# A change to a kernel

A Trainium2 kernel in raw Bass. Each change is traced through the code before it is run; then its result is given, and at the end why.

## The inputs

From the reference program:

~~~python
kernel_name = 'mk_adaln_d1_jaxref_r8_3aa023'
~~~

The reference program's inputs, by name, type and shape:

~~~text
L0_attn_x: float32 [4, 1024, 256]
L0_attn_Wk: float32 [256, 256]
L0_attn_bk: float32 [256]
L0_attn_Wv: float32 [256, 256]
L0_attn_bv: float32 [256]
L0_attn_Wr: float32 [256, 256]
L0_attn_br: float32 [256]
L0_attn_Wo: float32 [256, 256]
L0_attn_bo: float32 [256]
L0_attn_tmk: float32 [1, 1, 256]
L0_attn_tmv: float32 [1, 1, 256]
L0_attn_tmr: float32 [1, 1, 256]
L0_attn_time_decay: float32 [256]
L0_attn_time_first: float32 [256]
L0_ffn_gate_w: float32 [8, 256]
L0_ffn_Wg: float32 [8, 256, 64]
L0_ffn_Wu: float32 [8, 256, 64]
L0_ffn_Wd: float32 [8, 64, 256]
L0_ffn_sWg: float32 [256, 128]
L0_ffn_sWu: float32 [256, 128]
L0_ffn_sWd: float32 [128, 256]
L0_c: float32 [4, 256]
L0_wmod: float32 [256, 1536]
~~~

## The kernel

This version passes the check below. Parts that the changes do not touch are left out, as marked.

~~~python
from collections import namedtuple
from contextlib import ExitStack
import concourse.bass as bass
from concourse import mybir
ALU = mybir.AluOpType
ACT = mybir.ActivationFunctionType
AX = mybir.AxisListType
F32 = mybir.dt.float32
F32R = mybir.dt.float32r
P = 128
B, T, H = 4, 1024, 256
KH = H // P
CH = 512
TT = CH // P
NC = B * T // CH
E, M = 8, 64
NP = E * M // P
# ... lines 18 to 20 left out
K, V, R, O = range(4)
NROWS = 18
EXP_SET = "natural_log_exp_and_others"
SILU_SET = "silu_and_others"
Chunk = namedtuple("Chunk", "n batch half")
def chunk(n):
    return Chunk(n, n // 2, n % 2) if 0 <= n < NC else None
# ... lines 28 to 32 left out
def adaln_rwkv_moe(nc, x, Wk, bk, Wv, bv, Wr, br, Wo, bo, tmk, tmv, tmr, time_decay, time_first,
# ... lines 34 to 36 left out
    with ExitStack() as ctx:
        def sb(name, shape, dt=F32):
            return ctx.enter_context(nc.sbuf_tensor(name, shape, dt))
        def sem(name):
            return ctx.enter_context(nc.semaphore(name))
        ident = sb("ident", [P, P])
# ... lines 43 to 52 left out
        half_br = sb("half_br", [P, KH])
# ... lines 54 to 58 left out
        WT = sb("WT", [P, 4, KH, H])
# ... lines 60 to 70 left out
        sgm = sb("sgm", [P, KH, CH])
        state = sb("state", [P, 3, KH, CH + 1])
        arg = sb("arg", [P, 4, KH, CH])
        ev = sb("ev", [P, KH, CH])
        tmp = sb("tmp", [P, KH, CH])
        oT = sb("oT", [P, KH, CH])
        yT = sb("yT", [P, KH, CH])
# ... lines 78 to 100 left out
        rw = num
        mm = [ctx.enter_context(nc.psum_tensor(f"mm{i}", [P, CH], F32)) for i in range(4)]
        yo = [ctx.enter_context(nc.psum_tensor(f"yo{i}", [P, CH], F32)) for i in range(2)]
        tp = ctx.enter_context(nc.psum_tensor("tp", [P, CH], F32))
        cb = ctx.enter_context(nc.psum_tensor("cb", [P, CH], F32))
        comb_bank = {1: cb, 2: cb, 3: cb, 4: tp}
        UP_BANK = (0, 1, 2, 3, 0, 3, 0, 1, 2, 0)
        PROJECT_BANK = (1, 2, 3, 1, 2, 3)
# ... lines 109 to 125 left out
        norm1, norm2 = Norm("n1"), Norm("n2")
# ... lines 127 to 134 left out
        modc_mm, modc_done, gates_step, gates_done = (
            sem(n) for n in ("modc_mm", "modc_done", "gates_step", "gates_done"))
        w_turned, wt_done, wo_done, gwt_done = sem("w_turned"), sem("wt_done"), sem("wo_done"), sem("gwt_done")
# ... lines 138 to 142 left out
        kvr_mm = sem("kvr_mm")
# ... lines 144 to 148 left out
        exp_done = sem("exp_done")
        ev_done = sem("ev_done")
        bb_done = sem("bb_done")
        aa_done = sem("aa_done")
        part_done = sem("part_done")
# ... lines 154 to 158 left out
        sgm_done = sem("sgm_done")
        rw_done = sem("rw_done")
        attn_mm = sem("attn_mm")
        oT_done = sem("oT_done")
        attn_turned = sem("attn_turned")
        x1_done = sem("x1_done")
# ... lines 165 to 178 left out
        act_done = sem("act_done")
        down_mm = sem("down_mm")
        yT_done = sem("yT_done")
        down_turned = sem("down_turned")
        x2_done = sem("x2_done")
# ... lines 184 to 187 left out
        ROUTE_STEPS = 18
# ... lines 189 to 194 left out
        def _(sp):
# ... lines 196 to 226 left out
            last = chunk(NC - 1)
# ... lines 228 to 235 left out
        def _(pool):
# ... lines 237 to 251 left out
            def rstd(norm, c):
                direct = norm is norm1 and c.n == 0
                step = 3 * c.n - (2 if norm is norm1 and c.n else 0)
# ... lines 255 to 276 left out
        def _(ac):
            def normalise(norm, src, c):
                ac.wait_ge(norm.rstd_done, c.n + 1)
                wait(ac, norm.turned, KH * c.n)
                for t in range(TT):
                    nc.scalar.activation(norm.xn[:, t, :], src[:, t, :], ACT.Identity,
                                         bias=norm.shift[:, t:t + 1], scale=norm.rstd[:, t:t + 1]
                                         ).then_inc(norm.xn_done, 1)
            @of_chunk
            def normalise1(c):
                normalise(norm1, x_in[c.n % 3], c)
            @of_chunk
            def normalise2(c):
                normalise(norm2, x1[c.n % 3], c)
# ... lines 291 to 293 left out
            def affine1(c, kc):
                src = (tp, cb)[kc] if c.n < 2 else tp
                ac.wait_ge(norm1.turned, KH * c.n + kc + 1)
                wait(ac, mixed_done, 3 * KH * c.n)
                if c.n == 0:
                    ac.wait_ge(modc_done, 2)
                scale, shift = mod_of(1, kc, c), mod_of(0, kc, c)
                last = nc.scalar.activation(hT[c.half][:, kc, 1:CH + 1], src[:, :], ACT.Identity,
                                            bias=shift, scale=scale)
                if c.half == 0:
                    last = nc.scalar.activation(hT[1][:, kc, 0:1], src[:, CH - 1:CH], ACT.Identity,
                                                bias=shift, scale=scale)
                last.then_inc(norm1.h_done, 1)
            @of_chunk
            def affine2(c, kc):
                src = (tp, cb)[kc]
                if c.n == 0:
                    ac.wait_ge(modc_done, 4)
                ac.wait_ge(norm2.turned, KH * c.n + kc + 1)
                scale, shift = mod_of(3, kc, c), mod_of(2, kc, c)
                nc.scalar.activation(h2_h[:, kc, :], src[:, :], ACT.Identity, bias=shift, scale=scale)
                nc.scalar.activation(h2[:, kc, :], src[:, :], ACT.Identity, bias=shift, scale=scale
                                     ).then_inc(norm2.h_done, 1)
            @of_chunk
            def add_bias(c, j):
                w, kc = divmod(j, KH)
                ac.wait_ge(kvr_mm, 3 * KH * c.n + j + 1)
                nc.scalar.activation(kv[:, w, kc, :], mm[PROJECT_BANK[j]][:, :], ACT.Identity,
                                     bias=bias_cols[w][:, kc:kc + 1]).then_inc(kv_done, 1)
            @of_chunk
            def part_mix(c, w):
                if w == 0:
                    wait(ac, kvr_mm, 3 * KH * c.n)
                for kc in range(KH):
                    if w == 0:
                        ac.wait_ge(norm1.h_done, KH * c.n + kc + 1)
                    nc.scalar.activation(mixed[:, w, kc, :], hT[c.half][:, kc, 0:CH], ACT.Identity,
                                         scale=rest[:, KH * w + kc:KH * w + kc + 1]).then_inc(part_mixed, 1)
            def fall_of(c, j, h, sign, bias):
                ac.wait_ge(gain_done, KH * c.n + h + 1)
# ... lines 334 to 336 left out
            def state_falls(c, h):
                fall_of(c, 1, h, -1.0, decay)
                fall_of(c, 0, h, 1.0, fall)
            @of_chunk
            def state_exponentials(c, h):
                for n, j in enumerate((1, 0)):
                    ac.wait_ge(relu_done, 4 * KH * c.n + 2 * h + n + 1)
                    nc.scalar.activation(arg[:, j, h, :], arg[:, j, h, :], ACT.Exp, scale=-1.0
                                         ).then_inc(exp_done, 1)
            @of_chunk
            def output_falls(c):
                for j, sign, bias in ((2, 1.0, col["tf"]), (3, -1.0, minus_tf)):
                    for h in range(KH):
                        fall_of(c, j, h, sign, bias)
            @of_chunk
            def output_exponential(c, j):
                ac.wait_ge(relu_done, 4 * KH * c.n + KH * (j + 1))
                nc.scalar.activation(arg[:, j, :, :], arg[:, j, :, :], ACT.Exp, scale=-1.0).then_inc(exp_done, 1)
            @of_chunk
            def reciprocal_seed(c):
                ac.wait_ge(den_done, c.n + 1)
                nc.scalar.activation(rec, den, ACT.Ln).then_inc(ln_done, 1)
# ... lines 359 to 369 stand in the diff
                nc.scalar.activation(sg[:, e, :], mm[UP_BANK[2 * e]][:, :], ACT.Silu).then_inc(silu_done, 1)
            @of_chunk
            def attn_out(c, oc):
                ac.wait_ge(attn_mm, KH * c.n + oc + 1)
                if c.n == 0:
                    ac.wait_ge(gates_done, 1)
                nc.scalar.activation(oT[:, oc, :], yo[oc][:, :], ACT.Identity,
                                     scale=gates[:, 0, oc, c.batch:c.batch + 1],
                                     bias=gate_bo[:, oc, c.batch:c.batch + 1]).then_inc(oT_done, 1)
            @of_chunk
            def down_out(c, oc):
                ac.wait_ge(down_mm, KH * c.n + oc + 1)
                nc.scalar.activation(yT[:, oc, :], yo[oc][:, :], ACT.Identity,
                                     scale=gates[:, 1, oc, c.batch:c.batch + 1]).then_inc(yT_done, 1)
            @of_chunk
            def logits_out(c):
                ac.wait_ge(lgT_mm, c.n + 1)
                nc.scalar.activation(lgT[:, :], cb[0:2 * E, :], ACT.Identity).then_inc(lgT_done, 1)
            @of_chunk
            def gap_out(c):
                ac.wait_ge(gap_done, c.n + 1)
                nc.scalar.activation(r1[:, 3, :], r1[:, 2, :], ACT.Tanh, scale=0.5).then_inc(gap_tanh, 1)
            @of_chunk
            def comb_out(c):
                ac.wait_ge(comb_turned, c.n + 1)
                nc.scalar.activation(combT[0:2 * E, :], cb[0:2 * E, :], ACT.Identity).then_inc(combT_done, 1)
            def split_up(kc):
                ac.wait_ge(up_in, 8 * 16)
# ... lines 398 to 400 left out
            def first_step():
                cur, nxt = chunk(0), chunk(1)
                normalise1(nxt)
                reciprocal_seed(cur)
                affine1(nxt, 0)
# ... lines 406 to 412 stand in the diff
                split_up(0)
                add_bias(nxt, 1)
                split_up(1)
                attn_out(cur, 0)
                attn_out(cur, 1)
                state_falls(nxt, 0)
                nc.scalar.preload_act_table_set(EXP_SET)
                state_exponentials(nxt, 0)
                add_bias(nxt, 2)
                state_falls(nxt, 1)
                state_exponentials(nxt, 1)
                add_bias(nxt, 3)
                output_falls(nxt)
# ... lines 426 to 455 stand in the diff
                attn_out(cur, 0)
                attn_out(cur, 1)
                gap_out(prev)
                add_bias(nxt, 0)
                silu(prev, 2)
                add_bias(nxt, 1)
                comb_out(prev)
                state_falls(nxt, 0)
                silu(prev, 3)
                silu(prev, 4)
                nc.scalar.preload_act_table_set(EXP_SET)
                state_exponentials(nxt, 0)
                add_bias(nxt, 2)
                state_falls(nxt, 1)
# ... lines 470 to 475 stand in the diff
            ac.dma_start(cond_rows[:, :], cond).then_inc(cond_in, 16)
            for r0, src in ((0, tmk), (2, tmv), (4, tmr), (12, time_decay)):
                ac.dma_start(rows[r0:r0 + KH, :], src).then_inc(rows_in, 16)
            nc.scalar.preload_act_table_set(SILU_SET)
            ac.wait_ge(cond_turned, 1)
            nc.scalar.activation(condT[:, :], mm[0][:, 0:2 * B], ACT.Silu).then_inc(cond_done, 1)
            nc.scalar.preload_act_table_set(EXP_SET)
            ac.wait_ge(cols_done, 1)
            nc.scalar.activation(fall[:, :], col["td"], ACT.Exp).then_inc(fall_done, 1)
            ac.wait_ge(consts2_done, N_CONSTS2)
            for kc in range(KH):
                affine1(chunk(0), kc)
# ... lines 488 to 492 left out
            add_bias(chunk(0), 2)
            state_exponentials(chunk(0), 0)
            add_bias(chunk(0), 3)
            state_falls(chunk(0), 1)
            state_exponentials(chunk(0), 1)
            output_falls(chunk(0))
            output_exponential(chunk(0), 2)
            output_exponential(chunk(0), 3)
            ac.wait_ge(w_turned, O + 1)
            nc.scalar.activation(WT[:, O, :, :], yo[1][:, :].rearrange("p (k h) -> p k h", k=KH), ACT.Identity,
                                 scale=-0.5).then_inc(wo_done, 1)
            ac.wait_ge(w_turned, 5)
            for dst in (gw_hl[:, :, 0:E], gwT[:, :, :]):
# ... lines 506 to 512 stand in the diff
            def turn(norm, c, kc, dst):
                for t in range(TT):
                    last = nc.tensor.transpose(dst[:, t * P:(t + 1) * P], norm.xn[:, t, kc * P:(kc + 1) * P],
                                               ident[:, :])
                last.then_inc(norm.turned, 1)
            @of_chunk
            def turn1(c, kc):
                if kc == 0:
                    pe.wait_ge(norm1.xn_done, TT * (c.n + 1))
                    if c.n >= 2:
                        pe.wait_ge(norm2.h_done, KH * (c.n - 2) + 1)
                elif c.n == 1:
                    pe.wait_ge(gwt_done, 2)
                else:
# ... lines 527 to 540 stand in the diff
                    w, oc = divmod(j, KH)
                    if oc == 0:
                        pe.wait_ge(mixed_done, 3 * KH * c.n + KH * (w + 1))
                        if c.n == 0:
                            pe.wait_ge(wt_done, w + 1)
                    if j == 5:
# ... lines 547 to 551 left out
                    elif j >= 3:
                        pe.wait_ge(kv_done, 4 * c.n + j - 2)
                    elif c.n == 1:
                        pe.wait_ge(*((kv_done, 4), (sgm_done, 1), (sgm_done, 2))[j])
                    for kc in range(KH):
                        last = nc.tensor.matmul(mm[PROJECT_BANK[j]][:, :], WT[:, w, kc, oc * P:(oc + 1) * P],
# ... lines 558 to 592 stand in the diff
                if c.n == 0:
                    pe.wait_ge(gwt_done, 3)
                for kc in range(KH):
                    nc.tensor.matmul(cb[0:2 * E, :], gw_hl[:, kc, :], h2_h[:, kc, :],
                                     start=(kc == 0), stop=False, skip_group_check=True)
                    last = nc.tensor.matmul(cb[0:E, :], gw_hl[:, kc, 0:E], h2_l[:, kc, :],
                                            start=False, stop=(kc == KH - 1), skip_group_check=True)
                last.then_inc(lgT_mm, 1)
            @of_chunk
            def turn_logits(c):
                pe.wait_ge(lgT_done, c.n + 1)
                if chunk(c.n + 2):
                    pe.wait_ge(norm1.h_done, KH * (c.n + 3))
                for t in range(TT):
                    last = nc.tensor.transpose(tp[:, 2 * E * t:2 * E * (t + 1)], lgT[:, t * P:(t + 1) * P],
                                               ident[0:2 * E, 0:2 * E])
                last.then_inc(logits_mm, 1)
            @of_chunk
            def turn_comb(c):
                pe.wait_ge(comb_done, c.n + 1)
                for t in range(TT):
                    last = nc.tensor.transpose(cb[0:2 * E, t * P:(t + 1) * P], comb[:, t, :].bitcast(F32),
                                               ident[:, :])
                last.then_inc(comb_turned, 1)
            @of_chunk
            def up(c, i):
# ... lines 619 to 630 left out
                elif i == 2:
                    pe.wait_ge(*((silu_done, mine) if last_of else (sgm_done, KH * (c.n + 1) + 1)))
                elif i == 3:
                    pe.wait_ge(*((prod_done, mine - 2) if last_of else (sgm_done, KH * (c.n + 2))))
# ... lines 635 to 647 left out
                for w, rhs in ((w_up_h, h2_h), (w_up_h, h2_l), (w_up_l, h2_h)):
                    for kc in range(KH):
                        last = nc.tensor.matmul(mm[UP_BANK[i]][:, :], w[:, kc, gu, e * P:(e + 1) * P],
                                                rhs[:, kc, :], start=(n == 0), stop=(n == 3 * KH - 1))
                        n += 1
                last.then_inc(up_mm, 1)
            @of_chunk
            def spread_comb(c, e):
                if e == 1:
                    pe.wait_ge(combT_done, c.n + 1)
                elif e < 4:
                    pe.wait_ge(act_done, NP * c.n + e - 1)
                nc.tensor.matmul(comb_bank[e][:, :], sel[:, e - 1, :], combT[:, :], start=True, stop=True
                                 ).then_inc(comb_mm, 1)
            @of_chunk
            def down(c, oc):
                if oc == 0:
                    pe.wait_ge(act_done, NP * (c.n + 1))
# ... lines 666 to 668 left out
                if c.n == NC - 1:
                    pe.wait_ge(x2_done, 2 * c.n - 1 + oc)
                else:
                    pe.wait_ge(x1_done, 2 * c.n + 3 + oc)
                for e in range(NB):
                    last = nc.tensor.matmul(yo[oc][:, :], w_dn[:, e, oc * P:(oc + 1) * P], act[:, e, :],
# ... lines 675 to 725 stand in the diff
                    for oc in range(KH):
                        for kc in range(KH):
                            at = (n * KH + oc) * B
                            last = nc.tensor.matmul(
                                yo[0][:, at:at + B], wmod_sb[:, kc, q * H + oc * P:q * H + (oc + 1) * P],
                                condT[:, :].rearrange("p (b k) -> p k b", k=KH)[:, kc, :],
                                start=(kc == 0), stop=(kc == KH - 1))
                last.then_inc(modc_mm, 1)
            def turn_square(w, dst):
                pe.wait_ge(sq_in[w], 16)
                for kc in range(KH):
                    for oc in range(KH):
                        last = nc.tensor.transpose(dst[:, kc * H + oc * P:kc * H + (oc + 1) * P],
                                                   w_nat[:, w, oc, kc * P:(kc + 1) * P], ident[:, :])
                last.then_inc(w_turned, 1)
            pe.wait_ge(ident_done, 1)
            pe.wait_ge(cond_in, 16)
            nc.tensor.transpose(mm[0][:, 0:2 * B], cond_rows[:, :], ident[0:2 * B, 0:2 * B]).then_inc(cond_turned, 1)
# ... lines 744 to 748 left out
            nc.tensor.transpose(mm[1][:, 0:NROWS], rows[:, :], ident[0:NROWS, 0:NROWS]).then_inc(cols_turned, 1)
            pe.wait_ge(norm1.xn_done, TT)
            turn(norm1, chunk(0), 0, tp)
            turn(norm1, chunk(0), 1, cb)
            turn_square(K, mm[2])
            turn_square(V, mm[3])
            turn_square(R, yo[1])
            project(chunk(0), range(6))
            pe.wait_ge(mod2_in, 2 * 16)
            modulation(mods[2:])
            turn_square(O, yo[1])
            pe.wait_ge(gw_in, 16)
            for kc in range(KH):
# ... lines 762 to 768 stand in the diff
            def stats(norm, src, c, ready):
                wait(ve, norm.rstd_done, c.n)
                wait(ve, ready[0], ready[1])
                for t in range(TT):
                    nc.vector.bn_stats(norm.stats[:, t, :], src[:, t, :]).then_inc(norm.bn_done, 1)
                ve.wait_ge(norm.bn_done, TT * (c.n + 1))
                nc.vector.memset(pace[:, :], 0.0)
                for t in range(TT):
                    nc.vector.bn_aggr(norm.mv[:, t, :], norm.stats[:, t, :]).then_inc(norm.mv_done, 1)
            @of_chunk
            def stats1(c):
                stats(norm1, x_in[c.n % 3], c, (x_loaded[c.n % 3], 16 * (c.n // 3 + 1)))
            @of_chunk
            def mix(c, w):
                for kc in range(KH):
                    ve.wait_ge(part_mixed, 3 * KH * c.n + KH * w + kc + 1)
                    nc.vector.scalar_tensor_tensor(
                        out=mixed[:, w, kc, :], in0=hT[c.half][:, kc, 1:CH + 1],
                        scalar=mix_cols[w][:, kc:kc + 1], in1=mixed[:, w, kc, :],
                        op0=ALU.mult, op1=ALU.add).then_inc(mixed_done, 1)
            @of_chunk
            def scan_max(c, h):
# ... lines 791 to 808 left out
            def scan_sums(c, h):
                ve.wait_ge(kv_done, 4 * c.n + KH + h + 1)
                ve.wait_ge(exp_done, 6 * c.n + 2 * h + 1)
                nc.vector.tensor_tensor(ev[:, h, :], arg[:, 1, h, :], kv[:, V, h, :], ALU.mult
                                        ).then_inc(ev_done, 1)
                ve.wait_ge(exp_done, 6 * c.n + 2 * h + 2)
                nc.vector.tensor_tensor_scan(state[:, 2, h, 1:CH + 1], arg[:, 0, h, :], arg[:, 1, h, :],
                                             state[:, 2, h, 0:1], ALU.mult, ALU.add).then_inc(bb_done, 1)
                ve.wait_ge(ev_done, KH * c.n + h + 1)
                nc.vector.tensor_tensor_scan(state[:, 1, h, 1:CH + 1], arg[:, 0, h, :], ev[:, h, :],
                                             state[:, 1, h, 0:1], ALU.mult, ALU.add).then_inc(aa_done, 1)
            @of_chunk
            def out_sums(c, n):
                if n == 0:
                    ve.wait_ge(exp_done, 6 * c.n + 5)
                    ve.wait_ge(bb_done, KH * (c.n + 1))
                    nc.vector.tensor_tensor(den, e1_out, bb_prev, ALU.mult).then_inc(part_done, 1)
                elif n == 1:
                    ve.wait_ge(exp_done, 6 * c.n + 6)
                    ve.wait_ge(part_done, 3 * c.n + 1)
                    nc.vector.tensor_tensor(den, den, e2_out, ALU.add).then_inc(den_done, 1)
                elif n == 2:
                    ve.wait_ge(aa_done, KH * (c.n + 1))
# ... lines 832 to 837 stand in the diff
                    nc.vector.tensor_tensor(num, num, ev[:, :, :], ALU.add).then_inc(num_done, 1)
            @of_chunk
            def divide(c, n):
                if n == 0:
                    ve.wait_ge(rec_done, c.n + 1)
                    nc.vector.tensor_tensor(tmp[:, :, :], den, rec, ALU.mult).then_inc(newton_done, 1)
# ... lines 844 to 850 left out
                else:
                    ve.wait_ge(newton_done, 3 * c.n + 3)
                    ve.wait_ge(sgm_done, KH * (c.n + 1))
                    nc.vector.scalar_tensor_tensor(out=rw, in0=sgm[:, :, :], scalar=1.0, in1=num,
                                                   op0=ALU.add, op1=ALU.mult).then_inc(rw_done, 1)
            @of_chunk
            def residual1(c, k):
                if k == 0:
                    wait(ve, stored[c.n % 3], 16 * (c.n // 3))
                ve.wait_ge(attn_turned, 2 * c.n + k + 1)
                nc.vector.tensor_tensor(
                    x1[c.n % 3][:, 2 * k:2 * k + 2, :], yo[k][:, :].rearrange("p (t h) -> p t h", t=2),
                    x_in[c.n % 3][:, 2 * k:2 * k + 2, :], ALU.add).then_inc(x1_done, 1)
            @of_chunk
            def residual2(c, k):
                ve.wait_ge(down_turned, 2 * c.n + k + 1)
                nc.vector.tensor_tensor(
                    x1[c.n % 3][:, 2 * k:2 * k + 2, :], yo[k][:, :].rearrange("p (t h) -> p t h", t=2),
                    x1[c.n % 3][:, 2 * k:2 * k + 2, :], ALU.add).then_inc(x2_done, 1)
            @of_chunk
            def low_part(c):
                ve.wait_ge(norm2.h_done, KH * (c.n + 1))
                nc.vector.tensor_tensor(h2_l[:, :, :], h2, h2_h[:, :, :].bitcast(F32), ALU.subtract
                                        ).then_inc(h2lo_done, 1)
            @of_chunk
            def route(c, first, end):
# ... lines 877 to 879 left out
                V = nc.vector
# ... lines 881 to 930 left out
            def gate_up(c, e):
                ve.wait_ge(silu_done, NB * c.n + e + 1)
                ve.wait_ge(up_mm, 2 * (NB * c.n + e) + 2)
                if e == 0:
                    wait(ve, down_mm, KH * c.n)
                dst = sg if e else act
                nc.vector.tensor_tensor(dst[:, e, :], mm[UP_BANK[2 * e + 1]][:, :], sg[:, e, :], ALU.mult
                                        ).then_inc(prod_done, 1)
            @of_chunk
            def weigh(c, e):
                ve.wait_ge(comb_mm, NP * c.n + e)
                ve.wait_ge(prod_done, NB * c.n + e + 1)
                nc.vector.tensor_tensor(act[:, e, :], comb_bank[e][:, :], sg[:, e, :], ALU.mult).then_inc(act_done, 1)
            @of_chunk
            def stats2(c):
                stats(norm2, x1[c.n % 3], c, (x1_done, 2 * (c.n + 1)))
# ... lines 947 to 953 left out
            def first_step():
                cur, nxt, after = chunk(0), chunk(1), chunk(2)
# ... lines 956 to 961 left out
                scan_max(nxt, 0)
                mix(nxt, 2)
                scan_max(nxt, 1)
                low_up()
                residual1(cur, 0)
                residual1(cur, 1)
                stats2(cur)
                scan_sums(nxt, 0)
                stats1(after)
                scan_sums(nxt, 1)
                out_sums(nxt, 0)
                out_sums(nxt, 1)
                low_part(cur)
# ... lines 975 to 986 stand in the diff
                route(prev, 0, 4)
# ... lines 988 to 995 stand in the diff
                gate_up(prev, 3)
                weigh(prev, 2)
                residual1(cur, 0)
                residual1(cur, 1)
                stats2(cur)
                mix(nxt, 2)
                gate_up(prev, 4)
                weigh(prev, 3)
                weigh(prev, 4)
                stats1(after)
# ... lines 1006 to 1016 stand in the diff
            nc.vector.memset(sel[:, :, :].bitcast(F32), 0.0).then_inc(zeros_done, 1)
            nc.vector.memset(combT[:, :].bitcast(F32), 0.0).then_inc(zeros_done, 1)
            ve.wait_ge(zeros_done, 2)
            ve.wait_ge(sel_done, 2)
            nc.vector.tensor_copy(sel[0:2 * E, :, :], sel_f[:, :, :])
            stats1(chunk(0))
            ve.wait_ge(norm1.rstd_done, 1)
            for t in range(TT):
                nc.vector.tensor_scalar(norm1.xn[:, t, :], x_in[0][:, t, :], norm1.mv[:, t, 0:1],
                                        norm1.rstd[:, t:t + 1], ALU.subtract, ALU.mult).then_inc(norm1.xn_done, 1)
            def modulation(n):
                nc.vector.tensor_scalar(modc[:, n, :, :],
                                        yo[0][:, n * KH * B:(n + 1) * KH * B].rearrange("p (k b) -> p k b", b=B),
# ... lines 1030 to 1034 left out
            nc.vector.tensor_copy(cols[:, :], mm[1][:, 0:NROWS]).then_inc(cols_done, 1)
# ... lines 1036 to 1039 left out
            nc.vector.tensor_scalar(half_br[:, :], col["br"], 0.5, None, ALU.mult).then_inc(consts2_done, 1)
# ... lines 1041 to 1073 left out
                                           ).then_inc(gates_step, 1)
            ve.wait_ge(gates_step, 4)
            nc.vector.tensor_tensor(gate_bo[:, :, :], gates[:, 0, :, :],
                                    col["bo"].unsqueeze(2).to_broadcast([P, KH, B]), ALU.mult
                                    ).then_inc(gates_done, 1)
            ve.wait_ge(gwt_done, 2)
# ... lines 1080 to 1086 stand in the diff
        'L0_attn_time_first', 'L0_ffn_gate_w', 'L0_ffn_Wg', 'L0_ffn_Wu', 'L0_ffn_Wd', 'L0_ffn_sWg',
        'L0_ffn_sWu', 'L0_ffn_sWd', 'L0_c', 'L0_wmod']
_ROWS = {'L0_attn_bk', 'L0_attn_bv', 'L0_attn_br', 'L0_attn_tmk', 'L0_attn_tmv', 'L0_attn_tmr',
         'L0_attn_time_decay', 'L0_attn_time_first', 'L0_c'}
def kernel(**inputs):
# ... lines 1092 to 1107 left out
~~~

## The check

Each version is built for the chip and then run in the instruction-level simulator with its race detector on. The run must end, and the outputs must be finite and agree with the reference within bounds. A version can fail by a data race, a semaphore race, a deadlock, NaN or inf, wrong values, a read of memory that it has not written, or a refusal by the build. The simulator fills memory that was never written with NaN and refuses most reads of bytes that still belong to an earlier tile.

## Change 1, to the kernel above

~~~diff
--- before.py
+++ after.py
@@ -359,11 +359,10 @@
                 ac.wait_ge(ln_done, c.n + 1)
                 nc.scalar.activation(rec, rec, ACT.Exp, scale=-1.0).then_inc(rec_done, 1)
             @of_chunk
-            def tanh_r(c):
-                for kc in range(KH):
-                    ac.wait_ge(kvr_mm, 3 * KH * c.n + 2 * KH + kc + 1)
-                    nc.scalar.activation(sgm[:, kc, :], mm[PROJECT_BANK[4 + kc]][:, :], ACT.Tanh, scale=0.5,
-                                         bias=half_br[:, kc:kc + 1]).then_inc(sgm_done, 1)
+            def tanh_r(c, kc):
+                ac.wait_ge(kvr_mm, 3 * KH * c.n + 2 * KH + kc + 1)
+                nc.scalar.activation(sgm[:, kc, :], mm[PROJECT_BANK[4 + kc]][:, :], ACT.Tanh, scale=0.5,
+                                     bias=half_br[:, kc:kc + 1]).then_inc(sgm_done, 1)
             @of_chunk
             def silu(c, e):
                 ac.wait_ge(up_mm, 2 * (NB * c.n + e) + 1)
@@ -406,7 +405,8 @@
                 affine1(nxt, 1)
                 part_mix(nxt, 0)
                 nc.scalar.preload_act_table_set(SILU_SET)
-                tanh_r(cur)
+                tanh_r(cur, 0)
+                tanh_r(cur, 1)
                 part_mix(nxt, 1)
                 part_mix(nxt, 2)
                 add_bias(nxt, 0)
@@ -426,30 +426,20 @@
                 normalise2(cur)
                 output_exponential(nxt, 2)
                 output_exponential(nxt, 3)
-            def step(n):
-                before, prev, cur, nxt = (chunk(n + d) for d in (-2, -1, 0, 1))
-                if n == 1:
-                    affine2(prev, 0)
-                    affine2(prev, 1)
-                    normalise1(nxt)
-                else:
-                    normalise1(nxt)
-                    affine2(prev, 0)
-                    affine2(prev, 1)
+            def second_step():
+                prev, cur, nxt = (chunk(n) for n in range(3))
+                affine2(prev, 0)
+                affine2(prev, 1)
+                normalise1(nxt)
                 reciprocal_seed(cur)
                 affine1(nxt, 0)
                 nc.scalar.preload_act_table_set(SILU_SET)
-                tanh_r(cur)
-                if n == 1:
-                    silu(prev, 0)
-                    affine1(nxt, 1)
-                else:
-                    affine1(nxt, 1)
-                    silu(prev, 0)
+                tanh_r(cur, 0)
+                tanh_r(cur, 1)
+                silu(prev, 0)
+                affine1(nxt, 1)
                 logits_out(prev)
                 part_mix(nxt, 0)
-                down_out(before, 0)
-                down_out(before, 1)
                 silu(prev, 1)
                 part_mix(nxt, 1)
                 part_mix(nxt, 2)
@@ -470,6 +460,45 @@
                 state_exponentials(nxt, 1)
                 add_bias(nxt, 3)
                 output_falls(nxt)
+                normalise2(cur)
+                output_exponential(nxt, 2)
+                output_exponential(nxt, 3)
+            def step(n):
+                before, prev, cur, nxt = (chunk(n + d) for d in (-2, -1, 0, 1))
+                affine2(prev, 0)
+                affine2(prev, 1)
+                normalise1(nxt)
+                reciprocal_seed(cur)
+                affine1(nxt, 0)
+                nc.scalar.preload_act_table_set(SILU_SET)
+                tanh_r(cur, 0)
+                affine1(nxt, 1)
+                logits_out(prev)
+                tanh_r(cur, 1)
+                silu(prev, 0)
+                down_out(before, 0)
+                part_mix(nxt, 0)
+                part_mix(nxt, 1)
+                silu(prev, 1)
+                part_mix(nxt, 2)
+                down_out(before, 1)
+                add_bias(nxt, 0)
+                gap_out(prev)
+                attn_out(cur, 0)
+                silu(prev, 2)
+                attn_out(cur, 1)
+                add_bias(nxt, 1)
+                comb_out(prev)
+                silu(prev, 3)
+                state_falls(nxt, 0)
+                silu(prev, 4)
+                nc.scalar.preload_act_table_set(EXP_SET)
+                state_exponentials(nxt, 0)
+                state_falls(nxt, 1)
+                add_bias(nxt, 2)
+                output_falls(nxt)
+                state_exponentials(nxt, 1)
+                add_bias(nxt, 3)
                 normalise2(cur)
                 output_exponential(nxt, 2)
                 output_exponential(nxt, 3)
@@ -506,7 +535,8 @@
                 nc.scalar.activation(dst, cb[:, 0:KH * E].rearrange("p (k e) -> p k e", k=KH),
                                      ACT.Identity).then_inc(gwt_done, 1)
             first_step()
-            for n in range(1, NC + 2):
+            second_step()
+            for n in range(2, NC + 2):
                 step(n)
         @block.tensor
         def _(pe):
@@ -527,14 +557,13 @@
                     pe.wait_ge(norm1.h_done, KH * c.n + 1)
                 turn(norm1, c, kc, cb if kc == 1 and c.n == 1 else tp)
             @of_chunk
-            def turn2(c):
+            def turn2(c, kc):
                 pe.wait_ge(norm2.xn_done, TT * (c.n + 1))
                 if c.n:
-                    pe.wait_ge(act_done, NP * c.n)
+                    pe.wait_ge(act_done, NP * c.n - kc)
                 else:
-                    pe.wait_ge(norm1.h_done, KH * 2)
-                turn(norm2, c, 0, tp)
-                turn(norm2, c, 1, cb)
+                    pe.wait_ge(norm1.h_done, KH + kc + 1)
+                turn(norm2, c, kc, (tp, cb)[kc])
             @of_chunk
             def project(c, parts):
                 for j in parts:
@@ -558,35 +587,34 @@
                                                 mixed[:, w, kc, :], start=(kc == 0), stop=(kc == KH - 1))
                     last.then_inc(kvr_mm, 1)
             @of_chunk
-            def attn(c):
-                pe.wait_ge(rw_done, c.n + 1)
+            def attn(c, oc):
+                if oc == 0:
+                    pe.wait_ge(rw_done, c.n + 1)
                 if c.n == 0:
-                    pe.wait_ge(wo_done, 1)
-                    pe.wait_ge(gwt_done, 2)
-                    pe.wait_ge(gates_done, 1)
+                    if oc == 0:
+                        pe.wait_ge(wo_done, 1)
+                        pe.wait_ge(gwt_done, 2)
+                        pe.wait_ge(gates_done, 1)
                 elif c.n == 1:
-                    pe.wait_ge(x1_done, 2)
+                    pe.wait_ge(x1_done, oc + 1)
                 else:
-                    pe.wait_ge(yT_done, KH * (c.n - 1))
-                for oc in range(KH):
-                    for kc in range(KH):
-                        last = nc.tensor.matmul(yo[oc][:, :], WT[:, O, kc, oc * P:(oc + 1) * P], rw[:, kc, :],
-                                                start=(kc == 0), stop=(kc == KH - 1))
-                    last.then_inc(attn_mm, 1)
-            def turn_out(src, dst_done):
-                for t in range(TT):
+                    pe.wait_ge(yT_done, KH * (c.n - 2) + oc + 1)
+                for kc in range(KH):
+                    last = nc.tensor.matmul(yo[oc][:, :], WT[:, O, kc, oc * P:(oc + 1) * P], rw[:, kc, :],
+                                            start=(kc == 0), stop=(kc == KH - 1))
+                last.then_inc(attn_mm, 1)
+            def turn_out(src, k, dst_done):
+                for t in (2 * k, 2 * k + 1):
                     for oc in range(KH):
                         at = (t % 2) * H + oc * P
-                        last = nc.tensor.transpose(yo[t // 2][:, at:at + P], src[:, oc, t * P:(t + 1) * P],
-                                                   ident[:, :])
-                    if t % 2:
-                        last.then_inc(dst_done, 1)
-            @of_chunk
-            def turn_attn(c):
+                        last = nc.tensor.transpose(yo[k][:, at:at + P], src[:, oc, t * P:(t + 1) * P], ident[:, :])
+                last.then_inc(dst_done, 1)
+            @of_chunk
+            def turn_attn(c, k):
                 pe.wait_ge(oT_done, KH * (c.n + 1))
                 if c.n >= 2:
-                    pe.wait_ge(x2_done, 2 * (c.n - 1))
-                turn_out(oT, attn_turned)
+                    pe.wait_ge(x2_done, 2 * (c.n - 2) + k + 1)
+                turn_out(oT, k, attn_turned)
             @of_chunk
             def logits(c):
                 pe.wait_ge(h2lo_done, c.n + 1)
@@ -675,51 +703,88 @@
                                             start=(e == 0), stop=(e == NB - 1))
                 last.then_inc(down_mm, 1)
             @of_chunk
-            def turn_down(c):
+            def turn_down(c, k):
                 pe.wait_ge(yT_done, KH * (c.n + 1))
                 if chunk(c.n + 2):
-                    pe.wait_ge(oT_done, KH * (c.n + 3))
-                turn_out(yT, down_turned)
-            def step(n):
-                before, prev, cur, nxt = (chunk(n + d) for d in (-2, -1, 0, 1))
-                if n == 1:
-                    up(prev, 0)
-                    turn1(nxt, 0)
-                    up(prev, 1)
-                    logits(prev)
-                    up(prev, 2)
-                    turn1(nxt, 1)
-                else:
-                    turn1(nxt, 0)
-                    up(prev, 0)
-                    up(prev, 1)
-                    turn1(nxt, 1)
-                    logits(prev)
-                    up(prev, 2)
+                    pe.wait_ge(oT_done, KH * (c.n + 2) + k + 1)
+                turn_out(yT, k, down_turned)
+            def first_step():
+                cur, nxt = chunk(0), chunk(1)
+                turn1(nxt, 0)
+                turn1(nxt, 1)
+                project(nxt, (0, 1))
+                attn(cur, 0)
+                attn(cur, 1)
+                turn_attn(cur, 0)
+                turn_attn(cur, 1)
+                project(nxt, (2, 3, 4, 5))
+                turn2(cur, 0)
+                turn2(cur, 1)
+            def second_step():
+                prev, cur, nxt = (chunk(n) for n in range(3))
+                up(prev, 0)
+                turn1(nxt, 0)
+                up(prev, 1)
+                logits(prev)
+                up(prev, 2)
+                turn1(nxt, 1)
                 up(prev, 3)
                 turn_logits(prev)
                 up(prev, 4)
-                if n == 0:
-                    project(nxt, (0, 1))
-                    attn(cur)
-                else:
-                    attn(cur)
-                    project(nxt, (0, 1))
-                turn_down(before)
+                attn(cur, 0)
+                attn(cur, 1)
+                project(nxt, (0, 1))
                 up(prev, 5)
                 up(prev, 6)
                 turn_comb(prev)
                 up(prev, 7)
                 spread_comb(prev, 1)
                 up(prev, 8)
-                turn_attn(cur)
+                turn_attn(cur, 0)
+                turn_attn(cur, 1)
                 spread_comb(prev, 2)
                 up(prev, 9)
                 spread_comb(prev, 3)
                 spread_comb(prev, 4)
                 project(nxt, (2, 3, 4, 5))
                 down(prev, 0)
-                turn2(cur)
+                turn2(cur, 0)
+                turn2(cur, 1)
+                down(prev, 1)
+            def step(n):
+                before, prev, cur, nxt = (chunk(n + d) for d in (-2, -1, 0, 1))
+                turn1(nxt, 0)
+                up(prev, 0)
+                logits(prev)
+                turn1(nxt, 1)
+                up(prev, 1)
+                up(prev, 2)
+                turn_logits(prev)
+                up(prev, 3)
+                up(prev, 4)
+                attn(cur, 0)
+                project(nxt, (0,))
+                attn(cur, 1)
+                project(nxt, (1,))
+                turn_down(before, 0)
+                up(prev, 5)
+                turn_down(before, 1)
+                turn_comb(prev)
+                turn_attn(cur, 0)
+                up(prev, 6)
+                spread_comb(prev, 1)
+                up(prev, 7)
+                spread_comb(prev, 2)
+                up(prev, 8)
+                up(prev, 9)
+                spread_comb(prev, 3)
+                spread_comb(prev, 4)
+                turn_attn(cur, 1)
+                project(nxt, (2, 3, 4))
+                down(prev, 0)
+                turn2(cur, 0)
+                turn2(cur, 1)
+                project(nxt, (5,))
                 down(prev, 1)
             def modulation(parts):
                 for n, q in parts:
@@ -762,7 +827,9 @@
                 last = nc.tensor.transpose(cb[:, kc * E:(kc + 1) * E],
                                            gw[:, kc * P:(kc + 1) * P], ident[0:E, 0:E])
             last.then_inc(w_turned, 1)
-            for n in range(NC + 2):
+            first_step()
+            second_step()
+            for n in range(2, NC + 2):
                 step(n)
         @block.vector
         def _(ve):
@@ -832,6 +899,8 @@
                     wait(ve, attn_mm, KH * c.n)
                     nc.vector.tensor_tensor(num, e1_out, aa_prev, ALU.mult).then_inc(part_done, 1)
                 elif n == 3:
+                    ve.wait_ge(exp_done, 6 * c.n + 6)
+                    ve.wait_ge(aa_done, KH * (c.n + 1))
                     nc.vector.tensor_tensor(ev[:, :, :], e2_out, v_all, ALU.mult).then_inc(part_done, 1)
                 else:
                     ve.wait_ge(part_done, 3 * c.n + 3)
@@ -975,12 +1044,10 @@
                 out_sums(nxt, 2)
                 out_sums(nxt, 3)
                 out_sums(nxt, 4)
-            def step(n):
-                before, prev, cur, nxt, after = (chunk(n + d) for d in (-2, -1, 0, 1, 2))
-                divide(cur, 0)
-                divide(cur, 1)
-                divide(cur, 2)
-                divide(cur, 3)
+            def second_step():
+                prev, cur, nxt, after = (chunk(n) for n in range(4))
+                for n in range(4):
+                    divide(cur, n)
                 mix(nxt, 0)
                 gate_up(prev, 0)
                 gate_up(prev, 1)
@@ -988,8 +1055,6 @@
                 mix(nxt, 1)
                 route(prev, 4, ROUTE_STEPS + 1)
                 scan_max(nxt, 0)
-                residual2(before, 0)
-                residual2(before, 1)
                 scan_max(nxt, 1)
                 weigh(prev, 1)
                 gate_up(prev, 2)
@@ -1006,11 +1071,46 @@
                 scan_sums(nxt, 0)
                 scan_sums(nxt, 1)
                 out_sums(nxt, 0)
-                out_sums(nxt, 1)
-                low_part(cur)
+                out_sums(nxt, 3)
                 out_sums(nxt, 2)
+            def step(n):
+                before, prev, cur, nxt, after = (chunk(n + d) for d in (-2, -1, 0, 1, 2))
+                low_part(prev)
+                out_sums(cur, 1)
+                out_sums(cur, 4)
+                divide(cur, 0)
+                divide(cur, 1)
+                divide(cur, 2)
+                divide(cur, 3)
+                gate_up(prev, 0)
+                route(prev, 0, 4)
+                mix(nxt, 0)
+                route(prev, 4, 9)
+                gate_up(prev, 1)
+                route(prev, 9, 12)
+                mix(nxt, 1)
+                route(prev, 12, ROUTE_STEPS + 1)
+                scan_max(nxt, 0)
+                residual2(before, 0)
+                mix(nxt, 2)
+                residual2(before, 1)
+                gate_up(prev, 2)
+                weigh(prev, 1)
+                scan_max(nxt, 1)
+                weigh(prev, 2)
+                gate_up(prev, 3)
+                residual1(cur, 0)
+                gate_up(prev, 4)
+                weigh(prev, 3)
+                residual1(cur, 1)
+                weigh(prev, 4)
+                stats2(cur)
+                scan_sums(nxt, 0)
+                stats1(after)
+                scan_sums(nxt, 1)
+                out_sums(nxt, 0)
                 out_sums(nxt, 3)
-                out_sums(nxt, 4)
+                out_sums(nxt, 2)
             for e in range(E):
                 nc.vector.memset(prio[:, :, e], float(E - e))
             nc.vector.memset(hT[0][:, :, 0:1], 0.0)
@@ -1080,7 +1180,8 @@
             nc.vector.tensor_tensor(gw_hl[:, :, E:2 * E], gwT[:, :, :], gw_hl[:, :, 0:E].bitcast(F32),
                                     ALU.subtract).then_inc(gwt_done, 1)
             first_step()
-            for n in range(1, NC + 2):
+            second_step()
+            for n in range(2, NC + 2):
                 step(n)
 _INS = ['L0_attn_x', 'L0_attn_Wk', 'L0_attn_bk', 'L0_attn_Wv', 'L0_attn_bv', 'L0_attn_Wr', 'L0_attn_br',
         'L0_attn_Wo', 'L0_attn_bo', 'L0_attn_tmk', 'L0_attn_tmv', 'L0_attn_tmr', 'L0_attn_time_decay',
~~~

### Trace

**Step 1. The hunks in order.**
- ACT `tanh_r`: gains `kc`, one half per call. It touches `sgm`, banks 2 and 3, `kvr_mm` and `sgm_done`.
- ACT `first_step`: two `tanh_r` calls.
- ACT `second_step`/`step`: chunk 1 keeps the old order; from n=2 a new order moves `affine2`, `tanh_r`, `down_out`, `attn_out`, `silu`, `output_falls`.
- PE `turn2(c, kc)`: banks `tp`, `cb`; waits `act_done NP*c.n - kc` or `h_done KH+kc+1`.
- PE `attn`, `turn_out`, `turn_attn`, `turn_down`: split by bank `yo[0]`, `yo[1]` with per-half counts.
- PE bodies: three step functions, with `project` split (0),(1),(2,3,4),(5).
- DVE `out_sums` n==3: gains `exp_done` and `aa_done` waits.
- DVE bodies: `out_sums` order 0,3,2, with 1 and 4 (and `low_part`) deferred to the next step; `route` cut at 4, 9, 12.

**Step 2. tanh halves.** The first call waits `kvr_mm >= 6c+5` and reads bank 2; the second waits 6c+6 and reads bank 3. `sgm_done` still rises in kc order. `up` i=2 waits `KH*(c.n+1)+1`, which for c=1 is 5, the first half of chunk 2; i=3 waits 6, both halves. These match banks 2 and 3. PE reaches up 3 after `turn_logits`, which needs `affine1(nxt,1)` and `logits_out`; both precede `tanh_r(cur,1)` on ACT. No circle.

**Step 3. `tp` and `cb`.** At c=0, `turn2(0,0)` waits h_done 3 (the `tp` read of `affine1(1,0)`) and `turn2(0,1)` waits 4 (the `cb` read). At c=2 the waits are act_done 8 and 7. `comb_bank[4]` is `tp`, read by the weigh that makes 8; `comb_bank[3]` is `cb`, read by the one that makes 7. Each count is the last reader of its own bank. In step 2, `turn1(3,0)` waits norm2.h_done 3, `affine2(1,0)`'s read of `tp`; `turn1(3,1)` waits norm1.h_done 7. `logits(1)` writes `cb` after `h2lo_done`, which follows both affine2 halves.

**Step 4. `yo` halves.** Take n=2.
- `attn(2,0)` waits yT_done 1, `attn(2,1)` waits 2: `down_out(0,oc)`.
- `turn_down(0,0)` waits oT_done 5, `turn_down(0,1)` 6: `attn_out(2,k)` has read the bank.
- `turn_attn(2,0)` waits x2_done 1, `turn_attn(2,1)` 2: `residual2(0,k)`.
- `down(1,0)` waits x1_done 5, `down(1,1)` 6: `residual1(2,oc)`.

Each reuse of a bank waits for its reader. At n=8, `turn_down(6,k)` has no oT wait, but yT_done 14 covers both reads; `down(7,0)` waits x2_done 13, which is `residual2(6,0)`. At n=9 `turn_down(7,k)` follows yT_done 16.

**Step 5. Does swapping `weigh(prev,2)` and `gate_up(prev,3)` expose bank 1?** Up 7 writes bank 1, read by `gate_up(prev,3)`; `project(nxt,3)` rewrites it. Before, `spread_comb(3)`'s wait `act_done, NP*c.n + e - 1` covered weigh 2, which stood after gate_up 3. Now weigh 2 stands first, so that cover is gone. The printed `elif j >= 3` wait is only kv_done.

That branch is preceded by lines 547 to 551, which are left out. Bank 2 gives a clue: up 8 is read by `silu(prev,4)`, which in the passing ACT order follows `add_bias(nxt,1)`, so `kv_done 4c+2` alone never protected j=4 there. The final `elif c.n == 1` also leaves chunks from 2 on without a printed branch for j below 3. The unprinted lines evidently hold waits for those chunks, but their contents cannot be stated. This stays a risk, not a finding.

**Step 6. `out_sums` order.** For chunk 2 the increments of `part_done` are 0→7, 3→8, 2→9. The deferred 1 waits 7, and 4 waits 9. Moving 3 ahead of 2 removes its shelter behind 2's `aa_done` wait and behind 1's `exp_done 6c+6`; both are restated in the new lines. So `ev` is not rewritten under the aa scan, and `e2_out` is ready. `num` waits `attn_mm KH*c.n`, the PE read of `rw`.

The deferred 1 reads `e2_out`. The next `output_falls` waits `gain_done`, which depends on `scan_max`, later on DVE, so the read is finished. `den_done` for chunk 2 comes at the head of step 2, where `reciprocal_seed(cur)` waits for it.

**Step 7. Is any call lost or doubled?** Chunk 1's `out_sums` are all in `first_step`. Chunk 2 has 0,3,2 in `second_step` and 1,4 in step 2. `low_part(0)` is in `first_step`, `low_part(1)` in step 2, `low_part(7)` at n=8. `residual2(0)` and `down_out(0)` fall at n=2. All once.

**Step 8. Could h2 share bytes with `num` or `ev`?** `h2`, `den`, `num` and `rec` are used as views whose definitions are left out. Before, `low_part` stood ahead of `out_sums` 2 and 3; now those run ahead of the next `affine2`. An alias of h2 with `num` or `ev` would break values. No printed line shows such an alias; `ev` is declared as its own tensor.

**Step 9. Deadlock walk, n=2.** ACT: affine2, normalise1, seed (needs `low_part` then out 1), affine1 0, tanh 0, affine1 1. PE: turn1 0, up 0, logits, turn1 1, up 1 and 2, turn_logits, up 3 and 4, attn 0. `divide(cur,3)` needs tanh 1, which needs `logits_out`, already fed.

`add_bias(nxt,0)` needs project 0, hence `mix(nxt,0)`, after `route(prev,0,4)`. ACT then runs `gap_out`, so the first four route steps must not need `gap_tanh`. Those lines are not printed; the old split also put only 0 to 4 early.

`attn_out` 0 frees turn_down 0; up 5; `silu(prev,2)` and `attn_out` 1 free turn_down 1. `turn_comb` feeds `comb_out`, then `silu(prev,3)`. `weigh(prev,2)` follows `scan_max(nxt,1)`, fed by `add_bias(nxt,1)`, which ACT issues before `comb_out`. `gate_up(prev,4)` needs `silu(prev,4)`, ahead of the EXP section. Spread 4 precedes `turn_attn(cur,1)`, which `residual1(cur,1)` needs. No circle in the printed lines.

**Step 10. Tail of the step.** `normalise2(cur)` follows `add_bias(nxt,3)`, which needs project 3, issued before `turn2`. Project 5 comes after `turn2`, and nothing on ACT ahead of normalise2 needs it. `output_falls` before `state_exponentials(nxt,1)` leaves the order of falls (state 0, state 1, outputs) and of `exp_done` unchanged. The Pool order is not printed, but `first_step` already puts `scan_sums(nxt,0)` before `stats1(after)`.

**Step 11. Weighing.** Every printed count matches its bank and reader, and the reordered sums gained the waits they lost. The riskiest access is `project(nxt,3)` into bank 1 after the swap in step 5; only unprinted waits in `project` can close it. Were they absent, a PSUM race would come first; a wrong value from an alias or a hang through `gap_out` would rank behind. The forecast is a pass.

Verdict before the run: it passes the check (chance of passing: 68 in 100).

### Result

The version passed the check. It also gave the right result on a Trainium2 chip.

## Why change 1 passed

A near version failed with a data race:

~~~text
RaceCondition: Single-core race (core 0)
WRITE(ev) without proper synchronization with prior op READ(ev) which is DVE instruction #197, but this WRITE is only synchronized with DVE instructions through #196.
Prior Instruction I-2994 : DVE TensorScalarPtr wait:S[ev_done]>=6 out=[dt.float32@state_set+1540:[[3078, 128], [1, 512]]] in=[dt.float32@arg_set+512:[[4096, 128], [1, 512]], dt.float32@state_set+1539:[[3078, 128], [1, 1]], dt.float32@ev_set+512:[[1024, 128], [1, 512]]] op0=AluOpType.mult reverse0=False op1=AluOpType.add reverse1=False apply_transpose=False is_tensor_scalar_addr=False is_scalar_tensor_tensor=True is_tensor_tensor_scan=True negate_second_output=False  update:S[aa_done]++1
[cut]
~~~

From that version to this one:

~~~diff
--- before.py
+++ after.py
@@ -901,4 +901,5 @@
                 elif n == 3:
                     ve.wait_ge(exp_done, 6 * c.n + 6)
+                    ve.wait_ge(aa_done, KH * (c.n + 1))
                     nc.vector.tensor_tensor(ev[:, :, :], e2_out, v_all, ALU.mult).then_inc(part_done, 1)
                 else:
~~~

The change runs `out_sums(nxt, 3)` ahead of `out_sums(nxt, 2)`. Its product overwrites `ev[:, :, :]`, which the `aa` scans read. Formerly part 2's `ve.wait_ge(aa_done, KH * (c.n + 1))` stood earlier on the same queue and ordered that write. After the move only `out_sums(nxt, 0)` precedes it, and that waits on `bb_done`. In `scan_sums` the `bb` scan is issued before the `aa` scan, so `bb_done` does not cover the last reader.

The added `ve.wait_ge(aa_done, KH * (c.n + 1))` restores the order; the near version lacks exactly this line. Its message names the read: a scan waiting `ev_done>=6`, so chunk 2, half 1, updating `aa_done`, instruction #197. The write is ordered only through #196, likely the `bb` scan of that half. Chunk 2 is the first whose sums take the new order, in `second_step`.

The rule comes from the message: a Vector write over bytes that an earlier Vector instruction reads needs a wait reaching that reader, or an explicit drain between the two. The Trainium skill's Vector page measures stale same-engine read-after-write; for this write-after-read it shows no failure. The near version on a chip: not run.

The trace in hindsight. The forecast was right. Step 6 decided it: it names both shelters that part 3 lost, `aa_done` and `exp_done`, and the lines that restate them, and the near version's race is the first of these. 

Step 5 guessed: "evidently hold waits" concerns lines left out of `project`. The pass shows no race on bank 1 in the simulated run, without showing which line prevents it. Steps 6 (`gain_done`), 8 (an `h2` alias) and 9 (`gap_tanh`) also rested on lines left out. The simulator pass closes those doubts for this check, and the chip run gave right values. The trace ranked bank 1 riskiest; the run's evidence points at `ev`.

To carry over. When a Vector instruction that overwrites a buffer is moved ahead of another one on its queue, list the waits it inherited from that one, and check that those still before it reach the buffer's last reader, not merely an instruction issued just before that reader.
